# A change to a kernel

A Trainium2 kernel in raw Bass. Each change is traced through the code before it is run; then its result is given, and at the end why.

## The inputs

From the reference program:

~~~python
kernel_name = 'mk_gnn_ffn_d2_gnn_r8_6d3f58'
~~~

The reference program's inputs, by name, type and shape:

~~~text
x: float32 [1250, 512]
src: int32 [41250]
dst: int32 [41250]
edge_attr_512: float32 [41250, 512]
L0_gnn_Wm: float32 [512, 512]
L0_gnn_bm: float32 [512]
L0_gnn_Wu: float32 [512, 1024]
L0_gnn_bu: float32 [512]
L0_gnn_gamma: float32 [512]
L0_gnn_beta: float32 [512]
L0_ffn_router_w: float32 [8, 512]
L0_ffn_w1_all: float32 [8, 256, 512]
L0_ffn_b1_all: float32 [8, 256]
L0_ffn_w2_all: float32 [8, 512, 256]
L0_ffn_b2_all: float32 [8, 512]
L1_gnn_eps: float32 []
L1_gnn_W1: float32 [512, 1024]
L1_gnn_b1: float32 [1024]
L1_gnn_g1: float32 [1024]
L1_gnn_be1: float32 [1024]
L1_gnn_W2: float32 [1024, 512]
L1_gnn_b2: float32 [512]
L1_gnn_g2: float32 [512]
L1_gnn_be2: float32 [512]
L1_ffn_gfc1_w: float32 [512, 512]
L1_ffn_gfc1_b: float32 [512]
L1_ffn_gfc2_w: float32 [8, 512]
L1_ffn_gfc2_b: float32 [8]
L1_ffn_W1: float32 [256, 512]
L1_ffn_b1: float32 [256]
L1_ffn_W2: float32 [512, 256]
L1_ffn_b2: float32 [512]
L1_ffn_ln_g: float32 [512]
L1_ffn_ln_b: float32 [512]
L1_ffn_tv_W1: float32 [8, 256, 512]
L1_ffn_tv_b1: float32 [8, 256]
L1_ffn_tv_W2: float32 [8, 512, 256]
L1_ffn_tv_b2: float32 [8, 512]
L1_ffn_tv_ln_g: float32 [8, 512]
L1_ffn_tv_ln_b: float32 [8, 512]
~~~

## The kernel

This version passes the check below. Parts that the changes do not touch are left out, as marked.

~~~python
from contextlib import ExitStack
import concourse.bass as bass
from concourse import mybir
F32 = mybir.dt.float32
F32R = mybir.dt.float32r
F16 = mybir.dt.float16
BF16 = mybir.dt.bfloat16
I32 = mybir.dt.int32
U32 = mybir.dt.uint32
ALU = mybir.AluOpType
ACT = mybir.ActivationFunctionType
AX = mybir.AxisListType.X
P = 128
NODES, D, EDGES = 1250, 512, 41250
TILES, TP = 10, 125
KT = D // P
GROUP = 4
GROUPS = -(-EDGES // (GROUP * P))
CHUNKS = GROUPS * GROUP
EXPERTS, FF = 8, 256
HID = 1024
EPS = 1e-5
MERGE = 0.03
COLS = [(0, 417), (417, 417), (834, 416)]
NC3 = len(COLS)
BANKS = 8
VEC = {}
_at = 0
for _name, _n in [("bm", 4), ("moe_b1", 16), ("b1", 8), ("g1", 8), ("be1", 8), ("b2", 4), ("g2", 4),
                  ("be2", 4), ("gfc1_b", 4)]:
    VEC[_name] = (_at, _at + _n)
    _at += _n
NVEC = _at
def psum_jobs():
    jobs = [("deg", q) for q in range(3)]
    jobs += [("agg_in", c, f) for c in range(NC3) for f in range(KT)]
    jobs += [("agg", c, o) for c in range(NC3) for o in range(KT)]
    for t in range(TILES + 2):
        if t < TILES:
            jobs.append(("update", t))
        if t >= 2:
            jobs.append(("h1_T", t - 2))
    jobs.append(("router",))
    for e in range(EXPERTS):
        jobs += [("moe_hidden", e, m, c) for m in range(2) for c in range(NC3)]
        jobs += [("moe_out", e, t) for t in range(TILES)]
    jobs += [("gate_T", q) for q in range(3)]
    jobs += [("moe_bias", t) for t in range(TILES)]
    jobs += [("gin", c, f) for c in range(NC3) for f in range(KT)]
    jobs += [("up", h, c) for h in range(8) for c in range(NC3)]
    jobs += [("down", o, c) for o in range(KT) for c in range(NC3)]
    for t in range(TILES + 2):
        if t < TILES:
            jobs.append(("gin_T", t))
        if t >= 2:
            jobs.append(("h3_T", t - 2))
    jobs += [("gate_hidden", o, c) for o in range(KT) for c in range(NC3)]
    jobs += [("gates",)] + [("rows", r) for r in range(3)] + [("b1m",)]
    jobs += [("ffn_hidden", m, c) for m in range(2) for c in range(NC3)]
    jobs += [("ffn_out", t) for t in range(TILES)]
    return {job: n for n, job in enumerate(jobs)}
def norm_calls():
    calls = [("h0", t) for t in range(TILES)]
    for t in range(TILES):
        calls += [("update", t), ("x1", t)]
    calls += [("x2", t) for t in range(TILES)] + [("up", h) for h in range(8)] + [("down", h) for h in range(KT)]
    calls += [("x3", t) for t in range(TILES)] + [("y", t) for t in range(TILES)]
    return {call: n for n, call in enumerate(calls)}
def gnn_ffn_kernel(nc, a, out):
    job_number = psum_jobs()
    norm_number = norm_calls()
    with ExitStack() as ctx:
        def sb(name, shape, dt=F32):
            return ctx.enter_context(nc.sbuf_tensor(name, shape, dt))
        def sem(name):
            return ctx.enter_context(nc.semaphore(name))
        XR = sb("X", [P, TILES * D])
        H = sb("H", [TP, TILES, D])
        HT = sb("HT", [P, KT, NODES])
        AT = sb("AT", [P, TILES * NODES])
        U = sb("U", [P, 8 * NODES])
        W = sb("W", [P, 8192])
        rows = sb("rows", [TP, 3, D])
        hi = sb("hi", [P, GROUP, D], F32R)
        lo = sb("lo", [P, GROUP, D], F32R)
# ... lines 86 to 88 left out
        small = sb("small", [P, 208])
        rng = sb("rng", [2, 16], I32)
        AT3 = AT[0:TP, :].rearrange("p (s n) -> p s n", s=TILES)
        def view(region, at, parts, *shape):
            n = 1
            for s in shape:
                n *= s
            v = region[0:parts, at:at + n]
            if len(shape) == 2:
                return v.rearrange("p (a b) -> p a b", a=shape[0])
            return v
        X = view(XR, 0, TP, TILES, D)
        ZT = view(U, 0, P, KT, NODES)
        UP = KT * NODES
        a_row = view(U, UP, TP, NODES)
# ... lines 104 to 134 left out
        UT = view(U, 0, P, 8, NODES)
        eyeps = view(U, UP + 3900, TP, TP)
        w_msg = view(W, 0, P, KT, D)
        w_upd = view(W, 2048, P, 8, D)
        upd = [view(U, s * D, TP, D) for s in range(2)]
        act_out = [view(U, (2 + s) * D, TP, D) for s in range(2)]
        deg_eye = view(U, UP, TP, TILES, TP)
        moe_w1 = [view(U, UP + s * 1024, P, KT, FF) for s in range(2)]
        moe_w2 = [view(W, s * 1024, P, 2, D) for s in range(2)]
        w1 = view(W, 4096, P, KT, HID)
        w2 = view(W, 0, P, 8, D)
        tv_w1 = view(AT, 0, P, EXPERTS, KT * FF)
        gfc1 = view(AT, 8192, P, KT, D)
        ffn_w1 = view(AT, 10240, P, KT * FF)
        ffn_w2 = view(AT, 11264, P, 2 * D)
        tv_w2 = view(W, 0, P, EXPERTS, 2 * D)
        tv_rows = view(U, UP, EXPERTS + 1, FF + 3 * D)
        gfc2 = view(U, UP + 1800, P, KT, EXPERTS)
        gfc2_b = view(U, UP + 1840, 1, EXPERTS)
        gB9 = view(U, UP + 1900, EXPERTS + 1, 2, TP)
        ghmB = view(U, 4000, P, KT, P)
        ffn_hidden = view(U, 0, P, 2, NODES)
        psum = [ctx.enter_context(nc.psum_tensor(f"psum{b}", [P, 512], F32)) for b in range(BANKS)]
        ln_st = sb("ln_st", [TP, TILES, 6])
        ln_mv = sb("ln_mv", [TP, TILES, 2])
        ln_rs = sb("ln_rs", [TP, TILES])
        ln_ve = sb("ln_ve", [TP, TILES])
        bn_scale = sb("bn_scale", [P, 12])
        bn_shift = sb("bn_shift", [P, 12])
        degp = sb("degp", [TP, 3, TILES])
        deg = sb("deg", [TP, TILES])
        zeros = sb("zeros", [P, D], BF16)
        ch_stats = small[:, 16:34]
        ch_mv = small[:, 34:36]
        ch_rstd = small[:, 36:37]
# ... lines 170 to 177 left out
        pair_b1 = small[:, 74:78]
        eps1 = small[0:TP, 68:69]
        eps_in = small[0:TP, 69:70]
        last_first = small[0:TILES, 70:72]
        lo_n = small[0:TILES, 72:74]
        ones = small[:, 80:208]
        def Q(t):
            return job_number[t]
# ... lines 186 to 202 left out
        a_copied, s_copied, a_T, s_T, aT_copied, sT_copied = (
            [sem(f"{n}{p}") for p in range(2)] for n in ("a_copied", "s_copied", "a_T", "s_T", "aT_copied", "sT_copied"))
# ... lines 205 to 209 left out
        deg_diag = sem("deg_diag")
        var_ready, inv_std_ready = sem("var_ready"), sem("inv_std_ready")
        agg_ready, gelu_in, gelu_done = sem("agg_ready"), sem("gelu_in"), sem("gelu_done")
        h1_ready, pair_b1_set = sem("h1_ready"), sem("pair_b1_set")
        logits_in, exp_done, gate_ready = sem("logits_in"), sem("exp_done"), sem("gate_ready")
        diag_done, xh_done, bias_done = sem("diag_done"), sem("xh_done"), sem("bias_done")
        h2_ready, h3_ready = sem("h2_ready"), sem("h3_ready")
        up_norm, up_done = sem("up_norm"), sem("up_done")
        down_norm, down_done = sem("down_norm"), sem("down_done")
# ... lines 219 to 221 left out
        def slots(eng, n, *rings):
            half = eng.snap((n % 2) * GROUP, min_val=0, max_val=GROUP)
            return [[ring[:, bass.ds(half + j, 1), :].rearrange("p a d -> p (a d)") for j in range(GROUP)]
                    for ring in rings]
# ... lines 226 to 256 left out
        def full(eng, job, loops=0):
            n = Q(job)
            eng.wait_ge(bank_full[n % BANKS], loops + (n // BANKS + 1))
        def emptied(eng, job):
            n = Q(job)
            eng.wait_ge(bank_free[n % BANKS], n // BANKS + 1)
        def bank(job):
            return psum[Q(job) % BANKS]
        def frees(ins, job):
            ins.then_inc(bank_free[Q(job) % BANKS], 1)
        def tile(ap, t):
            return ap[:, :, t * TP:(t + 1) * TP]
        block = ctx.enter_context(nc.Block())
        @block.sync
        def _(sp):
            sp.dma_start(idx, a["edges"]).then_inc(idx_in, 16)
            for t in range(TILES):
                sp.dma_start(H[:, t, :], a["x"][t * TP:(t + 1) * TP, :]).then_inc(x_in, 16)
            sp.dma_start(vec[:, :], a["vec"]).then_inc(vec_in, 16)
            sp.dma_start(eps_in, a["eps"].broadcast_to([TP, 1])).then_inc(vec_in, 16)
            sp.dma_start(router_w[:, :, :], a["router_w"]).then_inc(landed["router_w"], 16)
            sp.dma_start(w_msg, a["w_msg"]).then_inc(wmsg_in, 16)
            for r in range(3):
                sp.dma_start(rows[:, r, :], a["rows"][r:r + 1, :].broadcast_to([TP, D])).then_inc(rows_in, 16)
            def load_tile(groups, t, p, u):
                def group(index, n, which):
                    rows_in_slot, = slots(sp, n, edge_rows)
                    for j in range(GROUP):
                        sp.wait_ge(hi_ready[j], n)
                        sp.wait_ge(lo_ready[j], n)
                        sp.dma_start(rows_in_slot[j],
                                     a["edge_attr"][bass.ds(index * (GROUP * P) + j * P, P), :])\
                          .then_inc(rows_landed[j], 16)
                groups.walk(t, group)
            Groups(sp, load_tile)
            for p in range(2):
                sp.wait_ge(s_T[p], TILES // 2 + 1)
            sp.dma_start(w_upd, a["w_upd"]).then_inc(wupd_in, 16)
            sp.wait_ge(agg_ready, NC3 * KT)
            for t in range(TILES):
                sp.dma_start(X[:, t, :], a["x"][t * TP:(t + 1) * TP, :]).then_inc(x_in, 16)
            full(sp, ("update", TILES - 1))
            for s in range(2):
                sp.dma_start(moe_w1[s], a["moe_w1"][s]).then_inc(moe_in[s], 16)
                sp.dma_start(moe_w2[s], a["moe_w2"][s]).then_inc(moe_in[s], 16)
            sp.dma_start(w1, a["w1"]).then_inc(landed["w1"], 16)
            sp.dma_start(moe_b2, a["moe_b2"]).then_inc(landed["moe_b2"], 16)
            with sp.Fori(0, EXPERTS // 2 - 1) as pair:
                for s in range(2):
                    full(sp, ("moe_out", s, TILES - 1), loops=pair * 4)
                    sp.dma_start(moe_w1[s], a["moe_w1"][bass.ds(pair * 2 + (2 + s), 1), :, :, :].rearrange("e p k f -> p (e k) f"))\
                      .then_inc(moe_in[s], 16)
                    sp.dma_start(moe_w2[s], a["moe_w2"][bass.ds(pair * 2 + (2 + s), 1), :, :, :].rearrange("e p k f -> p (e k) f"))\
                      .then_inc(moe_in[s], 16)
            full(sp, ("moe_out", EXPERTS - 1, TILES - 1))
            sp.dma_start(w2, a["w2"]).then_inc(landed["w2"], 16)
            full(sp, ("gin", NC3 - 1, KT - 1))
            sp.dma_start(gfc1, a["gfc1"]).then_inc(landed["tv_w1"], 16)
            sp.dma_start(tv_w1, a["tv_w1"]).then_inc(landed["tv_w1"], 16)
            sp.dma_start(ffn_w1, a["ffn_w1"]).then_inc(landed["tv_w1"], 16)
            sp.dma_start(ffn_w2, a["ffn_w2"]).then_inc(landed["tv_w1"], 16)
            full(sp, ("down", KT - 1, NC3 - 1))
            sp.dma_start(tv_rows, a["tv_rows"]).then_inc(landed["ffn_small"], 16)
            sp.dma_start(gfc2, a["gfc2"]).then_inc(landed["ffn_small"], 16)
            sp.dma_start(gfc2_b, a["gfc2_b"]).then_inc(landed["ffn_small"], 16)
            sp.dma_start(tv_w2, a["tv_w2"]).then_inc(landed["tv_w2"], 16)
            for t in range(TILES):
                sp.wait_ge(out_ready, t + 1)
                sp.dma_start(out[t * TP:(t + 1) * TP, :], X[:, t, :]).then_inc(stored, 16)
            sp.wait_ge(stored, 16 * TILES)
        @block.gpsimd
        def _(pl):
# ... lines 329 to 343 left out
            def inv_std(name, i):
                pl.wait_ge(var_ready, norm_number[name, i] + 1)
                if name in ("up", "down"):
                    o, v = ch_rstd, ch_ve
                else:
                    o, v = ln_rs[:, i:i + 1], ln_ve[:, i:i + 1]
                pl.tensor_tensor(o, v, minus_half[0:v.shape[0], :], ALU.pow).then_inc(inv_std_ready, 1)
# ... lines 351 to 353 left out
                def group(index, n, which):
                    rows_in_slot, = slots(pl, n, edge_rows)
                    for j in range(0, GROUP, 2):
                        pl.wait_ge(chunk_done[j], n + 1)
                        pl.wait_ge(hi_ready[j], n + 1)
                        pl.tensor_tensor(lo[:, j, :], rows_in_slot[j], hi[:, j, :].bitcast(F32),
                                         ALU.subtract).then_inc(lo_ready[j], 1)
# ... lines 361 to 367 left out
            full(pl, ("update", TILES - 1))
            pl.wait_ge(pool, 3)
            pl.tensor_scalar(eyeps, ident[0:TP, 0:TP], eps1, None, ALU.mult).then_inc(pool, 1)
            pl.wait_ge(pool, 4)
            for t in range(TILES):
                d = AT3[:, t, t * TP:(t + 1) * TP]
                pl.tensor_tensor(d, d, eyeps, ALU.add).then_inc(diag_done, 1)
            for t in range(TILES):
                inv_std("x2", t)
            for t in range(TILES):
                pl.wait_ge(h2_ready, t + 1)
                pl.tensor_tensor(X[:, t, :], X[:, t, :], H[:, t, :], ALU.add).then_inc(xh_done, 1)
            for name, n_out in (("up", 8), ("down", KT), ("x3", TILES)):
                for h in range(n_out):
# ... lines 382 to 392 left out
        def _(ac):
# ... lines 394 to 398 left out
            def copy_counts(q, p, u, t):
                c, w = COLS[q]
                nc.scalar.activation(a_row[:, c:c + w], psum[4 * p + 1 + q][0:TP, 0:w], ACT.Copy,
                                     accum_out=degp[:, q, bass.ds(t, 1)]).then_inc(a_copied[p], 1)
            def copy_counts_T(q, p, u, t):
                s = min(4, TILES - 4 * q)
                nc.scalar.activation(AT3[:, 4 * q:4 * q + s, bass.ds(t * TP, TP)],
                                     psum[4 * p + 1 + q][0:TP, 0:s * TP].rearrange("p (s n) -> p s n", s=s),
                                     ACT.Copy).then_inc(aT_copied[p], 1)
            def split_tile(groups, t, p, u):
                before = not (isinstance(t, int) and t == 0)
                bp, bu = 1 - p, (u if p else u - 1)
                prev = t - 1
                def group(index, n, which):
                    rows_in_slot, hot = slots(ac, n, edge_rows, dst_hot)
                    def first_part(j):
                        ac.wait_ge(rows_landed[j], n * 16)
                        ac.wait_ge(chunk_done[j], n + 1)
                        nc.scalar.activation(hi[:, j, :], rows_in_slot[j], ACT.Copy).then_inc(hi_ready[j], 1)
                    def target(j):
                        ac.wait_ge(hot_ready[j], n + 1)
                        nc.scalar.activation(dst_hot_r[:, j, 0:TP], hot[j][:, 0:TP], ACT.Copy).then_inc(dst_ready[j], 1)
                    def move_previous(j):
                        if before and which == 0:
                            if j == 0:
                                ac.wait_ge(chunk_done[GROUP - 1], n + 1)
                                ac.wait_ge(a_T[p], u)
                            copy_counts(j, bp, bu, prev)
                        if before and which == 1:
                            if j == 0:
                                ac.wait_ge(a_T[bp], bu + 1)
                            copy_counts_T(j, bp, bu, prev)
                    first_part(0)
                    for j in range(GROUP):
                        if j < GROUP - 1:
                            first_part(j + 1)
                        target(j)
                        if j < 3:
                            move_previous(j)
                groups.walk(t, group)
            for j in range(GROUP):
                ac.sem_inc(hi_ready[j], 1)
                ac.sem_inc(dst_ready[j], 1)
            for p in range(2):
                ac.sem_inc(a_copied[p], 3)
                ac.sem_inc(aT_copied[p], 3)
            groups = Groups(ac, split_tile)
            ac.wait_ge(chunk_done[GROUP - 1], ac.snap(groups.done, min_val=1, max_val=GROUPS * TILES) + 1)
            ac.wait_ge(a_T[0], TILES // 2 + 1)
            for q in range(3):
                copy_counts(q, 1, TILES // 2, TILES - 1)
            ac.wait_ge(a_T[1], TILES // 2 + 1)
            for q in range(3):
                copy_counts_T(q, 1, TILES // 2, TILES - 1)
            for q in range(3):
                w = min(4, TILES - 4 * q) * TP
                full(ac, ("deg", q))
                frees(nc.scalar.activation(degB[:, q * 500:q * 500 + w], bank(("deg", q))[:, 0:w], ACT.Copy), ("deg", q))
            for t in range(TILES + 2):
                if t < TILES:
                    emptied(ac, ("update", t))
                    nc.scalar.activation(act_out[t % 2], upd[t % 2], ACT.Gelu).then_inc(gelu_done, 1)
# ... lines 461 to 483 left out
                job = ("gate_T", q)
                full(ac, job)
                frees(nc.scalar.activation(gateT[:, q * 500:q * 500 + w], bank(job)[0:EXPERTS, 0:w], ACT.Copy), job)
            for q, (c, w) in enumerate(COLS):
                for f in range(KT):
                    job = ("gin", q, f)
                    full(ac, job)
                    frees(nc.scalar.activation(HT[:, f, c:c + w], bank(job)[:, 0:w], ACT.Copy), job)
            for name, arr, n_out, normed, finished, off, bvec in (
                    ("up", UT, 8, up_norm, up_done, 0, "b1"), ("down", HT, KT, down_norm, down_done, 8, "b2")):
                b0 = VEC[bvec][0]
# ... lines 495 to 531 left out
        def _(ve):
# ... lines 533 to 536 left out
            def settle():
                ve.wait_ge(dve, steps[0])
            def chain(ins):
                did(ins)
                settle()
            def layer_norm_stats(src, t):
                chain(nc.vector.bn_stats(ln_st[:, t, :], src))
                chain(nc.vector.bn_aggr(ln_mv[:, t, :], ln_st[:, t, :]))
                nc.vector.tensor_scalar(ln_ve[:, t:t + 1], ln_mv[:, t, 1:2], EPS, None, ALU.add).then_inc(var_ready, 1)
            def normalize(dst, src, name, t):
                ve.wait_ge(inv_std_ready, norm_number[name, t] + 1)
                return nc.vector.tensor_scalar(dst, src, ln_mv[:, t, 0:1], ln_rs[:, t:t + 1], ALU.subtract, ALU.mult)
# ... lines 549 to 582 left out
            def copy_sums(p, u):
                nc.vector.tensor_copy(s_row, psum[4 * p][0:TP, :]).then_inc(s_copied[p], 1)
            def copy_sums_T(p, t):
                nc.vector.tensor_copy(ZT[:, :, bass.ds(t * TP, TP)],
                                      psum[4 * p][:, 0:KT * TP].rearrange("p (k n) -> p k n", k=KT)).then_inc(sT_copied[p], 1)
# ... lines 588 to 591 left out
                def group(index, n, which):
                    rows_in_slot, hot, hot_src = slots(ve, n, edge_rows, dst_hot, src_hot)
                    def one_hots(j):
                        ve.wait_ge(chunk_done[j], n)
                        at = index * GROUP + j
                        nc.vector.tensor_scalar(hot_src[j], iota[:, :], src_f[:, bass.ds(at, 1)], None, ALU.is_equal)
                        nc.vector.tensor_scalar(hot[j][:, 0:TP], iota[:, bass.ds(t * TP, TP)],
                                                dst_f[:, bass.ds(at, 1)], None, ALU.is_equal).then_inc(hot_ready[j], 1)
                    def rest_part(j):
                        ve.wait_ge(chunk_done[j], n + 1)
                        ve.wait_ge(hi_ready[j], n + 1)
                        nc.vector.tensor_tensor(lo[:, j, :], rows_in_slot[j], hi[:, j, :].bitcast(F32),
                                                ALU.subtract).then_inc(lo_ready[j], 1)
                    for j in range(3):
                        one_hots(j)
                    rest_part(1)
                    if before and which == 0:
                        ve.wait_ge(chunk_done[GROUP - 1], n + 1)
                        ve.wait_ge(s_T[p], u)
                        copy_sums(bp, bu)
                    if before and which == 1:
                        ve.wait_ge(s_T[bp], bu + 1)
                        copy_sums_T(bp, prev)
                    one_hots(3)
                    rest_part(3)
# ... lines 617 to 624 left out
            groups = Groups(ve, hot_tile)
            ve.wait_ge(chunk_done[GROUP - 1], ve.snap(groups.done, min_val=1, max_val=GROUPS * TILES) + 1)
            ve.wait_ge(s_T[0], TILES // 2 + 1)
            copy_sums(1, TILES // 2)
            ve.wait_ge(s_T[1], TILES // 2 + 1)
            copy_sums_T(1, TILES - 1)
            for p in range(2):
                ve.wait_ge(a_copied[p], 3 * (TILES // 2 + 1))
            chain(nc.vector.tensor_tensor(deg[:, :], degp[:, 0, :], degp[:, 1, :], ALU.add))
            chain(nc.vector.tensor_tensor(deg[:, :], deg[:, :], degp[:, 2, :], ALU.add))
            for p in range(2):
                ve.wait_ge(a_T[p], TILES // 2 + 1)
            nc.vector.tensor_tensor(deg_eye, ident[0:TP, 0:TP].unsqueeze(1).broadcast_to([TP, TILES, TP]),
                                    deg[:, :].unsqueeze(2).broadcast_to([TP, TILES, TP]), ALU.mult).then_inc(deg_diag, 1)
            for q, (c, w) in enumerate(COLS):
                for f in range(KT):
                    job = ("agg_in", q, f)
                    full(ve, job)
                    frees(nc.vector.tensor_tensor(ZT[:, f, c:c + w], bank(job)[:, 0:w], ZT[:, f, c:c + w], ALU.add), job)
            for q in range(3):
                emptied(ve, ("deg", q))
            chain(nc.vector.tensor_scalar(recB, degB, 1.0, None, ALU.max))
            chain(nc.vector.reciprocal(recB, recB))
            chain(nc.vector.tensor_tensor(degB, degB, recB, ALU.mult))
            bm0 = VEC["bm"][0]
            ve.wait_ge(vec_in, 32)
            for q, (c, w) in enumerate(COLS):
                for o in range(KT):
                    job = ("agg", q, o)
# ... lines 654 to 718 left out
            for t in range(TILES + 1):
# ... lines 720 to 724 left out
                    layer_norm_stats(X[:, t, :], t)
                if t >= 1:
                    normalize(H[:, t - 1, :], X[:, t - 1, :], "x2", t - 1).then_inc(h2_ready, 1)
            for name, arr, n_out, normed, off, gv, bv in (("up", UT, 8, up_norm, 0, "g1", "be1"),
                                                          ("down", HT, KT, down_norm, 8, "g2", "be2")):
                for h in range(n_out):
                    for q, (c, w) in enumerate(COLS):
# ... lines 732 to 791 left out
        def _(pe):
            def take(job, loops=0):
                n = Q(job)
                if n >= BANKS:
                    pe.wait_ge(bank_free[n % BANKS], loops + n // BANKS)
                return psum[n % BANKS]
            def fills(ins, job):
                ins.then_inc(bank_full[Q(job) % BANKS], 1)
            def product(job, out_ap, pairs, loops=0):
                take(job, loops)
                for i, (l, r) in enumerate(pairs):
                    mm = nc.tensor.matmul(out_ap, l, r, start=(i == 0), stop=(i == len(pairs) - 1))
                fills(mm, job)
# ... lines 805 to 819 left out
            def turn(p, u):
                pe.wait_ge(a_copied[p], u * 3 + 3)
                for st in range(TILES):
                    mm = nc.tensor.transpose(psum[4 * p + 1 + st // 4][0:TP, (st % 4) * TP:(st % 4 + 1) * TP],
                                             a_row[:, st * TP:(st + 1) * TP], ident[0:TP, 0:TP])
                mm.then_inc(a_T[p], 1)
                pe.wait_ge(s_copied[p], u + 1)
                for f in range(KT):
                    mm = nc.tensor.transpose(psum[4 * p][:, f * TP:(f + 1) * TP], s_row[:, f * P:(f + 1) * P],
                                             ident[0:TP, 0:TP])
                mm.then_inc(s_T[p], 1)
# ... lines 831 to 839 left out
                def group(index, n, which):
                    hot, hot_src = slots(pe, n, dst_hot, src_hot)
                    for j in range(GROUP):
                        pe.wait_ge(hot_ready[j], n + 1)
                        for q, (c, w) in enumerate(COLS):
                            nc.tensor.matmul(psum[4 * p + 1 + q][0:TP, 0:w], hot[j][:, 0:TP], hot_src[j][:, c:c + w],
                                             start=False, stop=False, skip_group_check=True)
                        pe.wait_ge(dst_ready[j], n + 1)
                        nc.tensor.matmul(psum[4 * p][0:TP, :], dst_hot_r[:, j, 0:TP], hi[:, j, :], start=False, stop=False,
                                         skip_group_check=True)
                        pe.wait_ge(lo_ready[j], n + 2)
                        nc.tensor.matmul(psum[4 * p][0:TP, :], dst_hot_r[:, j, 0:TP], lo[:, j, :], start=False, stop=False,
                                         skip_group_check=True).then_inc(chunk_done[j], 1)
# ... lines 853 to 858 left out
                pe.sem_inc(s_T[p], 1)
            Groups(pe, sum_tile)
            turn(1, TILES // 2)
            for p in range(2):
                pe.wait_ge(aT_copied[p], 3 * (TILES // 2 + 1))
                pe.wait_ge(sT_copied[p], TILES // 2 + 1)
            pe.wait_ge(deg_diag, 1)
            for q in range(3):
                job = ("deg", q)
                b = take(job)
                for i in range(min(4, TILES - 4 * q)):
                    mm = nc.tensor.matmul(b[:, i * TP:(i + 1) * TP], ones[0:TP, :], deg_eye[:, 4 * q + i, :], start=True, stop=True)
                fills(mm, job)
            for q, (c, w) in enumerate(COLS):
                for f in range(KT):
                    job = ("agg_in", q, f)
                    product(job, bank(job)[:, 0:w],
                            [(H[:, s, f * P:(f + 1) * P], AT3[:, s, c:c + w]) for s in range(TILES)])
            pe.wait_ge(wmsg_in, 16)
            for q, (c, w) in enumerate(COLS):
                for o in range(KT):
                    if o == 0:
                        for f in range(KT):
                            emptied(pe, ("agg_in", q, f))
                    job = ("agg", q, o)
                    product(job, bank(job)[:, 0:w],
                            [(w_msg[:, k, o * P:(o + 1) * P], ZT[:, k, c:c + w]) for k in range(KT)])
            pe.wait_ge(wupd_in, 16)
            pe.wait_ge(agg_ready, NC3 * KT)
            def transposed(job, t):
                b = take(job)
# ... lines 890 to 938 left out
            for t in range(TILES):
                job = ("moe_bias", t)
                product(job, bank(job)[0:TP, :], [(gateT[:, t * TP:(t + 1) * TP], moe_b2)])
            pe.wait_ge(diag_done, TILES)
            pe.wait_ge(h2_ready, TILES)
            for q, (c, w) in enumerate(COLS):
                for f in range(KT):
                    job = ("gin", q, f)
                    product(job, bank(job)[:, 0:w],
                            [(H[:, s, f * P:(f + 1) * P], AT3[:, s, c:c + w]) for s in range(TILES)])
            pe.wait_ge(landed["w1"], 16)
            for q in range(NC3):
                for f in range(KT):
                    emptied(pe, ("gin", q, f))
            for h in range(8):
                for q, (c, w) in enumerate(COLS):
                    job = ("up", h, q)
# ... lines 956 to 1018 left out
def kernel(**inputs):
# ... lines 1020 to 1023 left out
    def kxm(w):
        return np.ascontiguousarray(w.reshape(-1, P, w.shape[1]).transpose(1, 0, 2))
    pad = GROUPS * GROUP * P - EDGES
    def chunked(i, fill):
        return np.concatenate([i, np.full(pad, fill, np.int32)]).reshape(CHUNKS, P).T
    def cols(v):
        return v.reshape(-1, P).T
# ... lines 1031 to 1054 left out
    aps = {n: nc.dram_tensor(f"in_{n}", v.shape, mybir.dt.from_np(v.dtype), kind="ExternalInput").ap()
           for n, v in f.items()}
    out = nc.dram_tensor("out", (NODES, D), F32, kind="ExternalOutput").ap()
    gnn_ffn_kernel(nc, aps, out)
    r = run_bass_kernel_spmd(nc, [{f"in_{n}": v for n, v in f.items()}], core_ids=[0])
    return r.results[0]["out"]
~~~

## The check

Each version is built for the chip and then run in the instruction-level simulator with its race detector on. The run must end, and the outputs must be finite and agree with the reference within bounds. A version can fail by a data race, a semaphore race, a deadlock, NaN or inf, wrong values, a read of memory that it has not written, or a refusal by the build. The simulator fills memory that was never written with NaN and refuses most reads of bytes that still belong to an earlier tile.

## Change 1, to the kernel above

~~~diff
--- before.py
+++ after.py
@@ -23,6 +23,8 @@
 MERGE = 0.03
 COLS = [(0, 417), (417, 417), (834, 416)]
 NC3 = len(COLS)
+SPANS = [(0, 500), (500, 500), (1000, 250)]
+F32R_INT = 4096
 BANKS = 8
 VEC = {}
 _at = 0
@@ -32,8 +34,10 @@
     _at += _n
 NVEC = _at
 def psum_jobs():
-    jobs = [("deg", q) for q in range(3)]
-    jobs += [("agg_in", c, f) for c in range(NC3) for f in range(KT)]
+    jobs = [("over",)]
+    jobs += [("agg_in", 0, c, f) for c in range(NC3) for f in range(2)]
+    jobs += [("deg", q) for q in range(3)]
+    jobs += [("agg_in", 1, c, f) for c in range(NC3) for f in range(2)]
     jobs += [("agg", c, o) for c in range(NC3) for o in range(KT)]
     for t in range(TILES + 2):
         if t < TILES:
@@ -46,7 +50,7 @@
         jobs += [("moe_out", e, t) for t in range(TILES)]
     jobs += [("gate_T", q) for q in range(3)]
     jobs += [("moe_bias", t) for t in range(TILES)]
-    jobs += [("gin", c, f) for c in range(NC3) for f in range(KT)]
+    jobs += [("gin", r, c, f) for r in range(2) for c in range(NC3) for f in range(2)]
     jobs += [("up", h, c) for h in range(8) for c in range(NC3)]
     jobs += [("down", o, c) for o in range(KT) for c in range(NC3)]
     for t in range(TILES + 2):
@@ -66,7 +70,7 @@
     calls += [("x2", t) for t in range(TILES)] + [("up", h) for h in range(8)] + [("down", h) for h in range(KT)]
     calls += [("x3", t) for t in range(TILES)] + [("y", t) for t in range(TILES)]
     return {call: n for n, call in enumerate(calls)}
-def gnn_ffn_kernel(nc, a, out):
+def gnn_ffn_kernel(nc, a, out, counts):
     job_number = psum_jobs()
     norm_number = norm_calls()
     with ExitStack() as ctx:
@@ -77,7 +81,9 @@
         XR = sb("X", [P, TILES * D])
         H = sb("H", [TP, TILES, D])
         HT = sb("HT", [P, KT, NODES])
-        AT = sb("AT", [P, TILES * NODES])
+        with nc.sbuf_tensor("AT", [P, TILES * NODES], F32R) as AT:
+            pass
+        late = sb("late", [P, TILES * NODES])
         U = sb("U", [P, 8 * NODES])
         W = sb("W", [P, 8192])
         rows = sb("rows", [TP, 3, D])
@@ -143,10 +149,10 @@
         moe_w2 = [view(W, s * 1024, P, 2, D) for s in range(2)]
         w1 = view(W, 4096, P, KT, HID)
         w2 = view(W, 0, P, 8, D)
-        tv_w1 = view(AT, 0, P, EXPERTS, KT * FF)
-        gfc1 = view(AT, 8192, P, KT, D)
-        ffn_w1 = view(AT, 10240, P, KT * FF)
-        ffn_w2 = view(AT, 11264, P, 2 * D)
+        tv_w1 = view(late, 0, P, EXPERTS, KT * FF)
+        gfc1 = view(late, 8192, P, KT, D)
+        ffn_w1 = view(late, 10240, P, KT * FF)
+        ffn_w2 = view(late, 11264, P, 2 * D)
         tv_w2 = view(W, 0, P, EXPERTS, 2 * D)
         tv_rows = view(U, UP, EXPERTS + 1, FF + 3 * D)
         gfc2 = view(U, UP + 1800, P, KT, EXPERTS)
@@ -154,6 +160,8 @@
         gB9 = view(U, UP + 1900, EXPERTS + 1, 2, TP)
         ghmB = view(U, 4000, P, KT, P)
         ffn_hidden = view(U, 0, P, 2, NODES)
+        hi_half, lo_half = (v[:, :, :].rearrange("p a (b d) -> p (a b) d", b=2) for v in (hi, lo))
+        exact = [[view(XR, 1250 + s * 500, TP, 500) for s in range(2)], [view(U, 2500 + s * 500, TP, 500) for s in range(2)]]
         psum = [ctx.enter_context(nc.psum_tensor(f"psum{b}", [P, 512], F32)) for b in range(BANKS)]
         ln_st = sb("ln_st", [TP, TILES, 6])
         ln_mv = sb("ln_mv", [TP, TILES, 2])
@@ -163,6 +171,7 @@
         bn_shift = sb("bn_shift", [P, 12])
         degp = sb("degp", [TP, 3, TILES])
         deg = sb("deg", [TP, TILES])
+        high_deg = small[0:TP, 0:TILES]
         zeros = sb("zeros", [P, D], BF16)
         ch_stats = small[:, 16:34]
         ch_mv = small[:, 34:36]
@@ -178,6 +187,8 @@
         pair_b1 = small[:, 74:78]
         eps1 = small[0:TP, 68:69]
         eps_in = small[0:TP, 69:70]
+        over_n = small[0:TP, 12:13]
+        over = small[0:1, 13:14].bitcast(I32)
         last_first = small[0:TILES, 70:72]
         lo_n = small[0:TILES, 72:74]
         ones = small[:, 80:208]
@@ -212,7 +223,12 @@
         agg_ready, gelu_in, gelu_done = sem("agg_ready"), sem("gelu_in"), sem("gelu_done")
         h1_ready, pair_b1_set = sem("h1_ready"), sem("pair_b1_set")
         logits_in, exp_done, gate_ready = sem("logits_in"), sem("exp_done"), sem("gate_ready")
-        diag_done, xh_done, bias_done = sem("diag_done"), sem("xh_done"), sem("bias_done")
+        xh_done, bias_done = sem("xh_done"), sem("bias_done")
+        counts_stored = sem("counts_stored")
+        over_in, over_ready = sem("over_in"), sem("over_ready")
+        split_hi, split_lo, split_used = sem("split_hi"), sem("split_lo"), sem("split_used")
+        exact_in = [sem(f"exact_counts_landed{s}") for s in range(2)]
+        exact_used = [sem(f"exact_counts_used{s}") for s in range(2)]
         h2_ready, h3_ready = sem("h2_ready"), sem("h3_ready")
         up_norm, up_done = sem("up_norm"), sem("up_done")
         down_norm, down_done = sem("down_norm"), sem("down_done")
@@ -266,6 +282,19 @@
             ins.then_inc(bank_free[Q(job) % BANKS], 1)
         def tile(ap, t):
             return ap[:, :, t * TP:(t + 1) * TP]
+        def half_slot(eng, layer, k):
+            n = layer * 2 * TILES + k
+            if n >= 2 * GROUP:
+                eng.wait_ge(split_used, n - 2 * GROUP + 1)
+            return n % (2 * GROUP)
+        def exact_blocks():
+            n, loads = 0, 0
+            for layer in range(2):
+                for r in range(2):
+                    for q, (c, w) in enumerate(SPANS):
+                        yield layer, r, q, n, loads
+                        n += TILES // 2
+                        loads += TILES // 2 * (w // TP)
         block = ctx.enter_context(nc.Block())
         @block.sync
         def _(sp):
@@ -292,6 +321,26 @@
             for p in range(2):
                 sp.wait_ge(s_T[p], TILES // 2 + 1)
             sp.dma_start(w_upd, a["w_upd"]).then_inc(wupd_in, 16)
+            sp.wait_ge(counts_stored, 16 * (TILES + 1))
+            over_reg = sp.alloc_register("over")
+            sp.wait_ge(over_ready, 1)
+            sp.reg_load(over_reg, over)
+            def load_exact(layer):
+                with sp.If(sp.snap(over_reg, min_val=0, max_val=NODES) > 0):
+                    for l, r, q, n, loads in exact_blocks():
+                        if l != layer:
+                            continue
+                        c, w = SPANS[q]
+                        with sp.Fori(0, TILES // 2) as i:
+                            froms = [sp.snap((i * 2 + s) * TP) for s in range(2)]
+                            for s in range(2):
+                                sp.wait_ge(exact_used[s], i + (n + 1))
+                                for b in range(w // TP):
+                                    sp.dma_start(exact[layer][s][:, b * TP:(b + 1) * TP],
+                                                 counts[c + b * TP:c + (b + 1) * TP, bass.ds(froms[s], TP)]
+                                                 .rearrange("n s -> s n"),
+                                                 allow_slow_non_contiguous=True).then_inc(exact_in[s], 16)
+            load_exact(0)
             sp.wait_ge(agg_ready, NC3 * KT)
             for t in range(TILES):
                 sp.dma_start(X[:, t, :], a["x"][t * TP:(t + 1) * TP, :]).then_inc(x_in, 16)
@@ -310,7 +359,9 @@
                       .then_inc(moe_in[s], 16)
             full(sp, ("moe_out", EXPERTS - 1, TILES - 1))
             sp.dma_start(w2, a["w2"]).then_inc(landed["w2"], 16)
-            full(sp, ("gin", NC3 - 1, KT - 1))
+            full(sp, ("moe_bias", TILES - 1))
+            load_exact(1)
+            full(sp, ("gin", 1, NC3 - 1, 1))
             sp.dma_start(gfc1, a["gfc1"]).then_inc(landed["tv_w1"], 16)
             sp.dma_start(tv_w1, a["tv_w1"]).then_inc(landed["tv_w1"], 16)
             sp.dma_start(ffn_w1, a["ffn_w1"]).then_inc(landed["tv_w1"], 16)
@@ -368,10 +419,6 @@
             full(pl, ("update", TILES - 1))
             pl.wait_ge(pool, 3)
             pl.tensor_scalar(eyeps, ident[0:TP, 0:TP], eps1, None, ALU.mult).then_inc(pool, 1)
-            pl.wait_ge(pool, 4)
-            for t in range(TILES):
-                d = AT3[:, t, t * TP:(t + 1) * TP]
-                pl.tensor_tensor(d, d, eyeps, ALU.add).then_inc(diag_done, 1)
             for t in range(TILES):
                 inv_std("x2", t)
             for t in range(TILES):
@@ -405,10 +452,19 @@
                 nc.scalar.activation(AT3[:, 4 * q:4 * q + s, bass.ds(t * TP, TP)],
                                      psum[4 * p + 1 + q][0:TP, 0:s * TP].rearrange("p (s n) -> p s n", s=s),
                                      ACT.Copy).then_inc(aT_copied[p], 1)
+            def store_counts(at):
+                ac.dma_start(counts[bass.ds(at, TP), :], a_row).then_inc(counts_stored, 16)
+            def split_half(layer, k):
+                r, s = divmod(k, TILES)
+                at = half_slot(ac, layer, k)
+                nc.scalar.activation(hi_half[0:TP, at, :], H[:, s, r * 256:(r + 1) * 256], ACT.Copy).then_inc(split_hi, 1)
             def split_tile(groups, t, p, u):
                 before = not (isinstance(t, int) and t == 0)
                 bp, bu = 1 - p, (u if p else u - 1)
                 prev = t - 1
+                if before:
+                    prev_at = prev * TP if isinstance(t, int) else ac.snap(prev * TP)
+                    stored_before = t * 16 if isinstance(t, int) else ac.snap(t * 16)
                 def group(index, n, which):
                     rows_in_slot, hot = slots(ac, n, edge_rows, dst_hot)
                     def first_part(j):
@@ -421,12 +477,14 @@
                     def move_previous(j):
                         if before and which == 0:
                             if j == 0:
+                                ac.wait_ge(counts_stored, stored_before)
                                 ac.wait_ge(chunk_done[GROUP - 1], n + 1)
                                 ac.wait_ge(a_T[p], u)
                             copy_counts(j, bp, bu, prev)
                         if before and which == 1:
                             if j == 0:
                                 ac.wait_ge(a_T[bp], bu + 1)
+                                store_counts(prev_at)
                             copy_counts_T(j, bp, bu, prev)
                     first_part(0)
                     for j in range(GROUP):
@@ -439,21 +497,28 @@
             for j in range(GROUP):
                 ac.sem_inc(hi_ready[j], 1)
                 ac.sem_inc(dst_ready[j], 1)
+            ac.sem_inc(counts_stored, 16)
             for p in range(2):
                 ac.sem_inc(a_copied[p], 3)
                 ac.sem_inc(aT_copied[p], 3)
             groups = Groups(ac, split_tile)
             ac.wait_ge(chunk_done[GROUP - 1], ac.snap(groups.done, min_val=1, max_val=GROUPS * TILES) + 1)
             ac.wait_ge(a_T[0], TILES // 2 + 1)
+            ac.wait_ge(counts_stored, 16 * TILES)
             for q in range(3):
                 copy_counts(q, 1, TILES // 2, TILES - 1)
             ac.wait_ge(a_T[1], TILES // 2 + 1)
+            store_counts((TILES - 1) * TP)
             for q in range(3):
                 copy_counts_T(q, 1, TILES // 2, TILES - 1)
+            for k in range(TILES + 5):
+                split_half(0, k)
             for q in range(3):
                 w = min(4, TILES - 4 * q) * TP
                 full(ac, ("deg", q))
                 frees(nc.scalar.activation(degB[:, q * 500:q * 500 + w], bank(("deg", q))[:, 0:w], ACT.Copy), ("deg", q))
+            for k in range(TILES + 5, 2 * TILES):
+                split_half(0, k)
             for t in range(TILES + 2):
                 if t < TILES:
                     emptied(ac, ("update", t))
@@ -484,11 +549,19 @@
                 job = ("gate_T", q)
                 full(ac, job)
                 frees(nc.scalar.activation(gateT[:, q * 500:q * 500 + w], bank(job)[0:EXPERTS, 0:w], ACT.Copy), job)
-            for q, (c, w) in enumerate(COLS):
-                for f in range(KT):
-                    job = ("gin", q, f)
-                    full(ac, job)
-                    frees(nc.scalar.activation(HT[:, f, c:c + w], bank(job)[:, 0:w], ACT.Copy), job)
+            for k in range(TILES + 5):
+                if k < TILES:
+                    ac.wait_ge(h2_ready, k + 1)
+                split_half(1, k)
+            for r in range(2):
+                for q, (c, w) in enumerate(SPANS):
+                    for f in range(2):
+                        job = ("gin", r, q, f)
+                        full(ac, job)
+                        frees(nc.scalar.activation(HT[:, 2 * r + f, c:c + w], bank(job)[:, 0:w], ACT.Copy), job)
+                if r == 0:
+                    for k in range(TILES + 5, 2 * TILES):
+                        split_half(1, k)
             for name, arr, n_out, normed, finished, off, bvec in (
                     ("up", UT, 8, up_norm, up_done, 0, "b1"), ("down", HT, KT, down_norm, down_done, 8, "b2")):
                 b0 = VEC[bvec][0]
@@ -626,21 +699,40 @@
             ve.wait_ge(chunk_done[GROUP - 1], ve.snap(groups.done, min_val=1, max_val=GROUPS * TILES) + 1)
             ve.wait_ge(s_T[0], TILES // 2 + 1)
             copy_sums(1, TILES // 2)
-            ve.wait_ge(s_T[1], TILES // 2 + 1)
-            copy_sums_T(1, TILES - 1)
             for p in range(2):
                 ve.wait_ge(a_copied[p], 3 * (TILES // 2 + 1))
             chain(nc.vector.tensor_tensor(deg[:, :], degp[:, 0, :], degp[:, 1, :], ALU.add))
             chain(nc.vector.tensor_tensor(deg[:, :], deg[:, :], degp[:, 2, :], ALU.add))
+            chain(nc.vector.tensor_scalar(high_deg, deg[:, :], float(F32R_INT), None, ALU.is_gt))
+            nc.vector.tensor_reduce(over_n, high_deg, AX, ALU.add).then_inc(over_in, 1)
+            full(ve, ("over",))
+            nc.vector.tensor_copy(over, bank(("over",))[0:1, 0:1]).then_inc(over_ready, 1)
+            ve.wait_ge(s_T[1], TILES // 2 + 1)
+            copy_sums_T(1, TILES - 1)
+            def split_half(layer, k):
+                r, s = divmod(k, TILES)
+                at = half_slot(ve, layer, k)
+                ve.wait_ge(split_hi, layer * 2 * TILES + k + 1)
+                nc.vector.tensor_tensor(lo_half[0:TP, at, :], H[:, s, r * 256:(r + 1) * 256],
+                                        hi_half[0:TP, at, :].bitcast(F32), ALU.subtract).then_inc(split_lo, 1)
+            for k in range(4):
+                split_half(0, k)
             for p in range(2):
                 ve.wait_ge(a_T[p], TILES // 2 + 1)
             nc.vector.tensor_tensor(deg_eye, ident[0:TP, 0:TP].unsqueeze(1).broadcast_to([TP, TILES, TP]),
                                     deg[:, :].unsqueeze(2).broadcast_to([TP, TILES, TP]), ALU.mult).then_inc(deg_diag, 1)
-            for q, (c, w) in enumerate(COLS):
-                for f in range(KT):
-                    job = ("agg_in", q, f)
-                    full(ve, job)
-                    frees(nc.vector.tensor_tensor(ZT[:, f, c:c + w], bank(job)[:, 0:w], ZT[:, f, c:c + w], ALU.add), job)
+            for k in range(4, TILES + 5):
+                split_half(0, k)
+            for r in range(2):
+                for q, (c, w) in enumerate(SPANS):
+                    for f in range(2):
+                        job = ("agg_in", r, q, f)
+                        z = ZT[:, 2 * r + f, c:c + w]
+                        full(ve, job)
+                        frees(nc.vector.tensor_tensor(z, bank(job)[:, 0:w], z, ALU.add), job)
+                if r == 0:
+                    for k in range(TILES + 5, 2 * TILES):
+                        split_half(0, k)
             for q in range(3):
                 emptied(ve, ("deg", q))
             chain(nc.vector.tensor_scalar(recB, degB, 1.0, None, ALU.max))
@@ -725,6 +817,10 @@
                     layer_norm_stats(X[:, t, :], t)
                 if t >= 1:
                     normalize(H[:, t - 1, :], X[:, t - 1, :], "x2", t - 1).then_inc(h2_ready, 1)
+                if t >= 2:
+                    split_half(1, t - 2)
+            for k in range(TILES - 1, 2 * TILES):
+                split_half(1, k)
             for name, arr, n_out, normed, off, gv, bv in (("up", UT, 8, up_norm, 0, "g1", "be1"),
                                                           ("down", HT, KT, down_norm, 8, "g2", "be2")):
                 for h in range(n_out):
@@ -859,27 +955,70 @@
                 pe.sem_inc(s_T[p], 1)
             Groups(pe, sum_tile)
             turn(1, TILES // 2)
+            pe.wait_ge(sT_copied[0], TILES // 2 + 1)
+            pe.wait_ge(over_in, 1)
+            product(("over",), bank(("over",))[0:1, 0:1], [(over_n, ones[0:TP, 0:1])])
             for p in range(2):
                 pe.wait_ge(aT_copied[p], 3 * (TILES // 2 + 1))
                 pe.wait_ge(sT_copied[p], TILES // 2 + 1)
-            pe.wait_ge(deg_diag, 1)
-            for q in range(3):
-                job = ("deg", q)
-                b = take(job)
-                for i in range(min(4, TILES - 4 * q)):
-                    mm = nc.tensor.matmul(b[:, i * TP:(i + 1) * TP], ones[0:TP, :], deg_eye[:, 4 * q + i, :], start=True, stop=True)
-                fills(mm, job)
-            for q, (c, w) in enumerate(COLS):
-                for f in range(KT):
-                    job = ("agg_in", q, f)
-                    product(job, bank(job)[:, 0:w],
-                            [(H[:, s, f * P:(f + 1) * P], AT3[:, s, c:c + w]) for s in range(TILES)])
+            over_reg = pe.alloc_register("over")
+            pe.wait_ge(over_ready, 1)
+            pe.reg_load(over_reg, over)
+            blocks = {(layer, r, q): (n, loads) for layer, r, q, n, loads in exact_blocks()}
+            for s in range(2):
+                pe.sem_inc(exact_used[s], 1)
+            def counts_product(name, layer, r):
+                many = pe.snap(over_reg, min_val=0, max_val=NODES)
+                with pe.If(many == 0):
+                    for s in range(TILES):
+                        n = (layer * 2 + r) * TILES + s
+                        for part, ready in ((hi_half, split_hi), (lo_half, split_lo)):
+                            pe.wait_ge(ready, n + 1)
+                            for f in range(2):
+                                for q, (c, w) in enumerate(SPANS):
+                                    job = (name, r, q, f)
+                                    opens = s == 0 and part is hi_half
+                                    b = take(job) if opens else bank(job)
+                                    mm = nc.tensor.matmul(b[:, 0:w], part[0:TP, n % (2 * GROUP), f * P:(f + 1) * P],
+                                                          AT3[:, s, c:c + w], start=opens, stop=False, skip_group_check=True)
+                        mm.then_inc(split_used, 1)
+                with pe.If(many > 0):
+                    pe.sem_inc(split_used, TILES)
+                    for q, (c, w) in enumerate(SPANS):
+                        first, loads = blocks[layer, r, q]
+                        for s in range(TILES):
+                            pe.wait_ge(exact_in[s % 2], 16 * (loads + (s // 2 + 1) * (w // TP)))
+                            for f in range(2):
+                                job = (name, r, q, f)
+                                b = take(job) if s == 0 else bank(job)
+                                mm = nc.tensor.matmul(b[:, 0:w], H[:, s, (2 * r + f) * P:(2 * r + f + 1) * P],
+                                                      exact[layer][s % 2][:, 0:w], start=(s == 0), stop=False,
+                                                      skip_group_check=True)
+                            mm.then_inc(exact_used[s % 2], 1)
+            for r in range(2):
+                counts_product("agg_in", 0, r)
+                for q, (c, w) in enumerate(SPANS):
+                    for f in range(2):
+                        job = ("agg_in", r, q, f)
+                        fills(nc.tensor.matmul(bank(job)[:, 0:1], zeros[:, 0:P], zeros[:, 0:1], start=False, stop=True,
+                                               skip_group_check=True), job)
+                if r == 0:
+                    pe.wait_ge(deg_diag, 1)
+                    for q in range(3):
+                        job = ("deg", q)
+                        b = take(job)
+                        for i in range(min(4, TILES - 4 * q)):
+                            mm = nc.tensor.matmul(b[:, i * TP:(i + 1) * TP], ones[0:TP, :], deg_eye[:, 4 * q + i, :],
+                                                  start=True, stop=True)
+                        fills(mm, job)
             pe.wait_ge(wmsg_in, 16)
             for q, (c, w) in enumerate(COLS):
                 for o in range(KT):
-                    if o == 0:
-                        for f in range(KT):
-                            emptied(pe, ("agg_in", q, f))
+                    if q == 0 and o == 0:
+                        for r in range(2):
+                            for c3 in range(NC3):
+                                for f in range(2):
+                                    emptied(pe, ("agg_in", r, c3, f))
                     job = ("agg", q, o)
                     product(job, bank(job)[:, 0:w],
                             [(w_msg[:, k, o * P:(o + 1) * P], ZT[:, k, c:c + w]) for k in range(KT)])
@@ -939,17 +1078,23 @@
             for t in range(TILES):
                 job = ("moe_bias", t)
                 product(job, bank(job)[0:TP, :], [(gateT[:, t * TP:(t + 1) * TP], moe_b2)])
-            pe.wait_ge(diag_done, TILES)
-            pe.wait_ge(h2_ready, TILES)
-            for q, (c, w) in enumerate(COLS):
-                for f in range(KT):
-                    job = ("gin", q, f)
-                    product(job, bank(job)[:, 0:w],
-                            [(H[:, s, f * P:(f + 1) * P], AT3[:, s, c:c + w]) for s in range(TILES)])
+            for r in range(2):
+                counts_product("gin", 1, r)
+                pe.wait_ge(h2_ready, TILES)
+                pe.wait_ge(pool, 4)
+                for q, (c, w) in enumerate(SPANS):
+                    for f in range(2):
+                        job = ("gin", r, q, f)
+                        for i in range(w // TP):
+                            t = c // TP + i
+                            mm = nc.tensor.matmul(bank(job)[:, i * TP:(i + 1) * TP], H[:, t, (2 * r + f) * P:(2 * r + f + 1) * P],
+                                                  eyeps, start=False, stop=(i == w // TP - 1), skip_group_check=True)
+                        fills(mm, job)
             pe.wait_ge(landed["w1"], 16)
-            for q in range(NC3):
-                for f in range(KT):
-                    emptied(pe, ("gin", q, f))
+            for r in range(2):
+                for q in range(NC3):
+                    for f in range(2):
+                        emptied(pe, ("gin", r, q, f))
             for h in range(8):
                 for q, (c, w) in enumerate(COLS):
                     job = ("up", h, q)
@@ -1055,6 +1200,7 @@
     aps = {n: nc.dram_tensor(f"in_{n}", v.shape, mybir.dt.from_np(v.dtype), kind="ExternalInput").ap()
            for n, v in f.items()}
     out = nc.dram_tensor("out", (NODES, D), F32, kind="ExternalOutput").ap()
-    gnn_ffn_kernel(nc, aps, out)
+    counts = nc.dram_tensor("counts", (NODES, NODES), F32, kind="Internal").ap()
+    gnn_ffn_kernel(nc, aps, out, counts)
     r = run_bass_kernel_spmd(nc, [{f"in_{n}": v for n, v in f.items()}], core_ids=[0])
     return r.results[0]["out"]
~~~

### Trace

1. The diff, in order.
   - Constants: adds SPANS (500, 500, 250) and F32R_INT.
   - `psum_jobs`: adds ("over",) first, then six agg_in for half 0, three deg, six agg_in for half 1. "gin" gets (r, c, f).
   - AT becomes an F32R tensor whose context closes at once. `late` has the same size, and the late weights move to it.
   - Views: adds hi_half/lo_half (8 half slots), exact[layer][s], high_deg, over_n and over (small 0:10, 12, 13).
   - Semaphores: removes diag_done; adds counts_stored, over_in/over_ready, split_hi/lo/used, exact_in/used.
   - SP: waits for all count stores, loads a register, adds conditional exact loads, and moves the gin wait.
   - Pool: the diagonal add goes away.
   - ACT: a DMA store of a_row per tile, high-part splits, gin evacuation by halves.
   - DVE: counts over-limit degrees, adds low-part splits, evacuates agg_in by halves.
   - PE: adds the over product, two branches per half, closing zero matmuls, deg between the halves, and eyeps matmuls for gin.
   - Host: an internal DRAM `counts`.

2. AT and `late`. Closing AT's context frees its 12500 columns, and `late` asks for the same size next, so SBUF does not grow. Can a late weight land over live counts? SP does `full(sp, ("gin", 1, NC3 - 1, 1))` before loading gfc1. That is PE's last gin job, and matmuls complete in program order, so every read of AT3 is over. Closed.

3. counts_stored values. ACT adds 16 at the start. For t=1, stored_before=16, met by that addition alone; its store brings 32. For t=5 the wait is 80, which is 16 plus four stores. After t=9 there are nine stores, 160, and the tail waits `16 * TILES` = 160. The last store brings 176, which SP awaits as `16 * (TILES + 1)`. a_row is not overwritten by the next copy_counts while a store reads it. The store also follows a_T[bp], so the copies it reads have completed. Closed for ACT.

4. Who else writes a_row's bytes? `a_row = view(U, UP, TP, NODES)` and `deg_eye = view(U, UP, TP, TILES, TP)` are the same 1250 columns. DVE writes deg_eye after `ve.wait_ge(a_T[p], TILES // 2 + 1)` and four splits, which wait on split_hi. ACT raises split_hi after it has issued the last `store_counts`, not after that store has landed. The Trainium skill's DMA page says only the full completion increment shows that a DMA is done, and no wait on counts_stored stands in the DVE code. Last store read against deg_eye write is therefore unordered, a possible race. Whether the two overlap depends on the length of a 625 KB store against three ACT copies and the splits.

5. The over product. DVE raises over_in after tensor_reduce, and high_deg is settled by `chain`. PE waits sT_copied[0] at 6 before writing psum[0], so tile 8's transposed sums are out of bank 0. The matmul has K=125, M=1, N=1, all legal. DVE waits `full(ve, ("over",))` and copies to `over` with over_ready. PE's turn needs s_copied[1], given before DVE reaches that wait. No cycle here. Both register readers wait over_ready >= 1. Closed.

6. Is bank 0 handed back after over? Job numbers: over=0; agg_in(0,c,f)=1 to 6; deg 0, 1, 2 = 7, 8, 9; agg_in(1,c,f)=10 to 15; agg starts at 16. `take` does, for n >= 8, `pe.wait_ge(bank_free[n % BANKS], loops + n // BANKS)`.
   - deg 0: n=7, no wait, bank 7.
   - deg 1: n=8, bank 0, waits bank_free[0] >= 1.

7. Who increments bank_free[0] by then? `frees(ins, job)` acts on jobs whose number is 0 modulo 8, so only job 0 could. The reader of job 0 is `nc.vector.tensor_copy(over, bank(("over",))[0:1, 0:1]).then_inc(over_ready, 1)`. It has no `frees`. Added sem_inc lines touch only counts_stored, exact_used and split_used. Job 8's own frees is ACT's degB copy for deg 1, behind `full(ac, ("deg", 1))`, which PE raises only after take.

8. Could an unseen initial increment of bank_free[0] cover it? `emptied` in the passing code waits n // BANKS + 1. For old deg 0 (n=0) that is 1, given by ACT's frees before DVE read degB. A preset one would let that wait pass before the copy, so the scheme counts from zero. The unchanged hidden lines know no job "over". The count stays one short.

9. Does PE reach that wait? Every half-0 agg_in job is below 8, so take does not wait in `counts_product("agg_in", 0, 0)`. Average in-degree is about 33, so the many == 0 branch is expected. s=0 needs split_hi 1 and split_lo 1; s=9 needs 10. ACT runs k=0 to 14, where k=8 waits split_used >= 1 and k=14 waits 7. DVE runs 4, then deg_eye, then up to k=14. PE's per-s increments reach 10. This flows. The zero matmuls close jobs 1 to 6, deg_diag is met, and deg 0 is filled. Then deg 1 waits for ever. The other branch reaches the same place.

10. The consequence. ACT frees deg 0 and stands in full(deg, 1). DVE empties agg_in half 0, then waits in its low splits for split_hi 16, as ACT's k=15 to 19 stand behind the deg copies. SP is held at agg_ready. Nothing else can raise bank_free[0].

11. Remaining places.
   - half_slot reuse: slot n % 8 waits for split_used n-7, the matching release.
   - The zero closing matmul adds 0 to column 0 with start=False. Harmless.
   - gin: eyeps is awaited by `pool` 4 and H by h2_ready. The diagonal term eps1*H[t] is added through identity*eps1 into columns i*125, which matches the removed diagonal add.
   - exact[0] lies over XR 1250:2250; hidden views there are not known, and its loads run only if over > 0.
   - hi_half and lo_half are F32R against F32R AT3; legal on the printed lines.

12. Weighing. The missing release of bank 0 after "over" stops PE at deg 1 on every schedule and for every input. The a_row/deg_eye overlap lies slightly earlier in program order but depends on how the last store stands against DVE. It is the second candidate, and a strict order-based detector could name it first. The certain fault leads, so the forecast is a hang.

Verdict before the run: it deadlocks (chance of passing: 3 in 100).

### Result

The version failed with a data race.

~~~text
RaceCondition: Single-core race (core 0)
WRITE(U) without proper synchronization with prior op READ(U) that updates counts_stored to 176, but this WRITE only waited on counts_stored >= 160. The prior op is SDMA packets on HWDGE queue of Activation (qActDynamicHW) engines 0,1,2,3,4 (#9 on engine 0).
Prior Instruction I-3803 : ACT DMACopy wait:S[a_T1]>=6 out=[dt.float32@counts_set+1406250:[[1250, 125], [1, 1250]]] in=[dt.float32@U_set+5000:[[10000, 125], [1, 1250]]] queue=qActDynamicHW mode=Copy oob_is_err=True cce_op=AluOpType.bypass single_packet=False ant_dge_precooked=True  update:S[counts_stored]+=16
Current Instruction I-6397 : DVE TensorTensor wait:S[a_T1]>=6 out=[dt.float32@U_set+5000:[[10000, 125], [1, 1250]]] in=[dt.float32@ident_set:[[128, 125], [0, 10], [1, 125]], dt.float32@deg_set:[[10, 125], [1, 10], [0, 125]]] op=AluOpType.mult  update:S[deg_diag]++1
~~~

## Trying a fix

Step 4 found this: DVE's `deg_eye` write at `U_set+5000` waited for `counts_stored` 160, not the last `a_row` store's 176. DVE must wait for 176. Steps 6 to 8 found job 0's missing `bank_free[0]` release, which PE can give once `over_ready` is 1.

~~~diff
--- before.py
+++ after.py
@@ -720,4 +720,5 @@
             for p in range(2):
                 ve.wait_ge(a_T[p], TILES // 2 + 1)
+            ve.wait_ge(counts_stored, 16 * (TILES + 1))
             nc.vector.tensor_tensor(deg_eye, ident[0:TP, 0:TP].unsqueeze(1).broadcast_to([TP, TILES, TP]),
                                     deg[:, :].unsqueeze(2).broadcast_to([TP, TILES, TP]), ALU.mult).then_inc(deg_diag, 1)
@@ -964,4 +965,5 @@
             over_reg = pe.alloc_register("over")
             pe.wait_ge(over_ready, 1)
+            pe.sem_inc(bank_free[Q(("over",)) % BANKS], 1)
             pe.reg_load(over_reg, over)
             blocks = {(layer, r, q): (n, loads) for layer, r, q, n, loads in exact_blocks()}
~~~

The store needs nothing later from DVE, so waiting for 176 adds no cycle. PE's increment follows the DVE read of bank 0, giving `deg` 1 its count of 1; ACT's release then makes 2, as `emptied` expects. The main remaining risk is a hidden view over `eyeps`, now read until gin, or over `small` columns 0 to 13. The printed later waits balance, so a pass is likelier than not. Chance of passing: 77 in 100.

The patched version passed the check.

The run confirms that the reported pair is ordered once DVE waits for 176; the patched version was not run on a chip. It cures the race and keeps the change whole, giving up only the overlap of the last store with `deg_eye` and later DVE work. The bank 0 release was never tested alone, so no run shows the need for that hunk; it rests on the count over the printed lines.

## Why change 1 failed

What decides the case is that nothing DVE waited for came after the last store's read of `a_row`; the store's full completion increment, to 176, would have shown that it was done. The Trainium skill's page "DMA: Bandwidth & Descriptors" states that only the full increment means that all of a DMA's data has landed. Before the change PE's transposes were the last readers of `a_row`, and DVE's waits on `a_T` covered them.

The race is real on a chip too: rows of the last tile in `counts` could take deg_eye values. Only `load_exact` reads `counts`, into the `exact` tiles that the `many > 0` branch multiplies, so the harm reaches the output only when some degree exceeds 4096 (not run).

The trace in hindsight. Step 4 found the exact pair, but step 12 went wrong. It ranked this race second because overlap "depends on how the last store stands against DVE".

That assumed elapsed time decides, while the detector judges by semaphore order, whatever the durations. Program order settled the ranking as well: PE reaches deg 0 only after `pe.wait_ge(deg_diag, 1)`, and deg_diag is raised by the very write that races. The racing write therefore always precedes the hang at deg 1. Step 12 even conceded that such a detector "could name it first", yet left the forecast at a deadlock.

The second fault, in steps 6 to 10, recounts correctly on the printed lines. The failing run stopped earlier and the patched version has the release, so no run showed that hang.

To carry over. When a change adds a DMA that reads a scratch buffer, list every view over those bytes and require each later write to be ordered after that DMA's read. For a compute engine's write, a wait that covers the DMA's full count gives that order. Rank an unordered pair ahead of a hang whenever the hang lies downstream of both accesses.
